# A change to a kernel

A Trainium2 kernel in Tile for eight cores. Each change is traced through the code before it is run; then its result is given, and at the end why.

## The inputs

From the reference program:

~~~python
kernel_name = 'mk_adaln_d1_jaxref_r4_4d9074'
~~~

The reference program's inputs, by name, type and shape, before any split over the cores:

~~~text
L0_attn_x: bfloat16 [4, 1024, 256]
L0_attn_Wq: bfloat16 [256, 256]
L0_attn_Wv: bfloat16 [256, 256]
L0_attn_Wo: bfloat16 [256, 256]
L0_attn_Wg: bfloat16 [256, 256]
L0_attn_beta: bfloat16 [16]
L0_attn_ln_gamma: bfloat16 [256]
L0_attn_ln_beta: bfloat16 [256]
L0_ffn_Wg: bfloat16 [256, 8]
L0_ffn_bg: bfloat16 [8]
L0_ffn_W1: bfloat16 [8, 256, 1024]
L0_ffn_b1: bfloat16 [8, 1024]
L0_ffn_W2: bfloat16 [8, 1024, 256]
L0_ffn_b2: bfloat16 [8, 256]
L0_c: bfloat16 [4, 256]
L0_wmod: bfloat16 [256, 1536]
~~~

## The kernel

This version passes the check below. Parts that the changes do not touch are left out, as marked.

~~~python
import numpy as np
import concourse.bass as bass
from concourse import mybir
from concourse.kernels.custom_comms.operand import get_peer_info
from concourse.libnrt import PhysicalAddress, logical_to_physical_core_id
BF = mybir.dt.bfloat16
F32 = mybir.dt.float32
I32 = mybir.dt.int32
U32 = mybir.dt.uint32
I16 = mybir.dt.int16
ALU = mybir.AluOpType
ACT = mybir.ActivationFunctionType
AX = mybir.AxisListType
D = 256
NT = 4
E = 8
FF = 1024
N0 = 160
NR = N0 - 128
BS = 64
NOV = 3
NBX = 12
W = E * N0
BIG = 512.0
CAP = 1229.0
GROUPS = [list(range(8))]
PIECES = ((0,), (1,), (2,), (3,))
def _rank_pa(arm, r):
    phys = logical_to_physical_core_id(arm.logical - arm.logical % 8 + r, arm.node_id_4)
    return PhysicalAddress.from_phys(phys, node_id=arm.node_id_4)
def input_shard_spec():
    return {
        "L0_attn_x": (("core_a", "core_b"), None, None),
        "L0_c": (("core_a", "core_b"), None),
    }
# ... lines 36 to 38 left out
    ident = np.eye(128)
    ut = (p[:, None] < p[None, :]).astype(np.float64)
    ones = np.ones((128, 128))
    cd = np.eye(128) - 1.0 / 256
    co = np.full((128, 128), -1.0 / 256)
# ... lines 44 to 59 left out
def kernel(tc, ins, outs):
    nc = tc.nc
    V, S, G, T = nc.vector, nc.scalar, nc.gpsimd, nc.tensor
# ... lines 63 to 69 left out
    with ExitStack() as st:
        cp = st.enter_context(tc.tile_pool(name="const", bufs=1))
        wp = st.enter_context(tc.tile_pool(name="work", bufs=3))
        sta = ExitStack()
        ap = sta.enter_context(tc.tile_pool(name="att", bufs=1))
        ps = sta.enter_context(tc.tile_pool(name="ps", bufs=6, space=bass.MemoryType.PSUM))
        psm = sta.enter_context(tc.tile_pool(name="psm", bufs=1, space=bass.MemoryType.PSUM))
        cnt_i = [0]
        cur = [cp]
        def sb(shape, dt=F32, name=None, pool=None):
            pool = pool or cur[0]
            cnt_i[0] += 1
            return pool.tile(shape, dt, name=(name or "t") + str(cnt_i[0]))
        def pst(shape, dt=F32):
            cnt_i[0] += 1
            return ps.tile(shape, dt, tag="g", name="g" + str(cnt_i[0]))
        warm = sb([128, 1], F32, "warm")
        V.memset(warm[:], 0.0)
        S.activation(out=warm[:], in_=warm[:], func=ACT.Gelu_apprx_tanh)
        x_prev = sb([128, NT, D], BF, "xp")
        nc.scalar.dma_start(out=x_prev[:], in_=x_in[0, 0:512, :].rearrange("(i p) d -> p i d", p=128))
        bet16 = sb([16, 1], BF, "b16")
        nc.scalar.dma_start(out=bet16[:], in_=ins["L0_attn_beta"].rearrange("(p o) -> p o", o=1))
        ccol = sb([128, 2], BF, "cc")
        nc.scalar.dma_start(out=ccol[:], in_=ins["L0_c"][0, :].rearrange("(k p) -> p k", p=128))
        x_own = sb([128, NT, D], BF, "xo")
        nc.sync.dma_start(out=x_own[:], in_=x_in[0, bass.ds(half * 512, 512), :].rearrange("(i p) d -> p i d", p=128))
        base = sb([128, 768], BF, "base")
        nc.sync.dma_start(out=base[:], in_=base_d[:, :])
        ident, ut, ones = base[:, 0:128], base[:, 128:256], base[:, 256:384]
        cd, co = base[:, 384:512], base[:, 512:640]
        ranku = base[:, 640:768]
        cur[0] = ap
        wmod = sb([128, 2, 1536], BF, "wmod")
        wmv = ins["L0_wmod"].rearrange("(k p) d -> p k d", p=128)
        nc.sync.dma_start(out=wmod[:, :, 0:768], in_=wmv[:, :, 0:768])
        wnat = {}
        for nm in ("Wv", "Wg", "Wq"):
            wnat[nm] = sb([128, 2, D], BF, nm)
            nc.sync.dma_start(out=wnat[nm][:], in_=ins["L0_attn_" + nm].rearrange("(k p) d -> p k d", p=128))
        nc.sync.dma_start(out=wmod[:, :, 768:1536], in_=wmv[:, :, 768:1536])
        wnat["Wo"] = sb([128, 2, D], BF, "Wo")
        nc.sync.dma_start(out=wnat["Wo"][:], in_=ins["L0_attn_Wo"].rearrange("(k p) d -> p k d", p=128))
        cur[0] = cp
        onesf = sb([128, 512], F32, "onesf")
        G.memset(onesf[:], 1.0)
# ... lines 116 to 119 left out
        G.iota(hsi[:], [[1, 16], [0, 16]], base=0, channel_multiplier=-1)
        G.tensor_scalar(out=hs[:], in0=hsi[:], scalar1=0.0, scalar2=None, op0=ALU.is_equal)
        sel16 = hs[:].rearrange("h a b -> h (a b)")
        gbcol = sb([128, 2, 2], BF, "gb")
        nc.sync.dma_start(out=gbcol[:, 0, :], in_=ins["L0_attn_ln_gamma"].rearrange("(k p) -> p k", p=128))
        nc.sync.dma_start(out=gbcol[:, 1, :], in_=ins["L0_attn_ln_beta"].rearrange("(k p) -> p k", p=128))
        core = sb([128, 192], F32, "core")
        nc.sync.dma_start(out=core[:], in_=core_d[bass.ds(pid, 1), :, :].rearrange("o p f -> (o p) f"))
# ... lines 128 to 144 left out
        onecol = sb([128, 1], BF, "onec")
        G.memset(onecol[:], 1.0 / 256)
        def rstd_of(var_ap, n, eng=G, floor=False):
            ve = sb([128, n], F32, "ve")
            if floor:
                eng.tensor_scalar(out=ve[:], in0=var_ap, scalar1=0.0, scalar2=1e-5, op0=ALU.max, op1=ALU.add)
            else:
                eng.tensor_scalar(out=ve[:], in0=var_ap, scalar1=1e-5, scalar2=None, op0=ALU.add)
            r = sb([128, n], F32, "rs")
            G.tensor_tensor(out=r[:], in0=ve[:], in1=mhalf[:, 0:n], op=ALU.pow)
            return r
        def stats(xs):
            stt = sb([128, NT, 6], F32, "st")
            mv = sb([128, NT, 2], F32, "mv")
            for i in range(NT):
                V.bn_stats(out=stt[:, i, :], in_=xs[:, i, :])
                V.bn_aggr(out=mv[:, i, :], in_=stt[:, i, :])
            return mv
        def normalize(xs, mean, r):
            nmr = sb([128, NT], F32, "nmr")
            V.scalar_tensor_tensor(out=nmr[:], in0=mean, scalar=-1.0, in1=r[:], op0=ALU.mult, op1=ALU.mult)
            xn_ = sb([128, NT, D], BF, "xn")
            for i in (0, 2, 1, 3):
                if i < 2:
                    V.tensor_scalar(out=xn_[:, i, :], in0=xs[:, i, :], scalar1=r[:, i : i + 1], scalar2=nmr[:, i : i + 1], op0=ALU.mult, op1=ALU.add)
                else:
                    S.activation(out=xn_[:, i, :], in_=xs[:, i, :], func=ACT.Identity, scale=r[:, i : i + 1], bias=nmr[:, i : i + 1])
            return xn_
        def transpose_rows(xn_, scale, bias):
            hT_ = sb([128, 2, 512], BF, "hT")
            for k in range(2):
                tp_ = pst([128, 512], BF)
                for i in range(NT):
                    T.transpose(tp_[:, i * 128 : (i + 1) * 128], xn_[:, i, k * 128 : (k + 1) * 128], ident)
                if k == 0:
                    S.activation(out=hT_[:, k, :], in_=tp_[:], func=ACT.Identity, scale=scale[:, k : k + 1], bias=bias[:, k : k + 1])
                else:
                    V.tensor_scalar(out=hT_[:, k, :], in0=tp_[:], scalar1=scale[:, k : k + 1], scalar2=bias[:, k : k + 1], op0=ALU.mult, op1=ALU.add)
            return hT_
        def tanh(out, in_, scale):
            S.activation(out=out, in_=in_, func=ACT.Tanh, scale=scale)
        cur[0] = ap
        lam16 = sb([16, 1], F32, "l16")
        tanh(lam16[:], bet16[:], 0.5)
        tcol = sb([128, 2], F32, "tc")
        tanh(tcol[:], ccol[:], 0.5)
        mv = stats(x_own)
        r1 = rstd_of(mv[:, :, 1], NT, V)
        V.tensor_scalar(out=lam16[:], in0=lam16[:], scalar1=0.5, scalar2=0.5, op0=ALU.mult, op1=ALU.add)
        s2 = sb([128, 2], F32, "s2")
        V.scalar_tensor_tensor(out=s2[:], in0=tcol[:], scalar=1.0, in1=ccol[:], op0=ALU.add, op1=ALU.mult)
        sc = sb([128, 2], BF, "sc")
        S.activation(out=sc[:], in_=s2[:], func=ACT.Copy, scale=0.5)
        pwr = sb([16, 512], BF, "pwr")
        V.memset(pwr[:, 511:512], 1.0)
        V.tensor_tensor_scan(out=pwr[:, 0:511][:, ::-1], data0=lam16[:].to_broadcast([16, 511]), data1=onesf[0:16, 1:512], initial=1.0, op0=ALU.mult, op1=ALU.mult)
        wt_ps = pst([128, NT, 16], BF)
        for i in range(NT):
            T.transpose(wt_ps[:, i, :], pwr[:, i * 128 : (i + 1) * 128], ident[0:16, 0:16])
        mvp = stats(x_prev)
        rp = rstd_of(mvp[:, :, 1], NT, V)
        nmp = sb([128, NT], F32, "nmp")
        V.tensor_scalar(out=nmp[:], in0=mvp[:, :, 0], scalar1=-1.0, scalar2=None, op0=ALU.mult)
        wt = sb([128, 3, NT, 16], BF, "wt")
        S.copy(out=wt[:, 0], in_=wt_ps[:])
        xn = normalize(x_own, mv[:, :, 0], r1)
        mcol = sb([128, 12], F32, "mcol", cp)
        mc_ps = psm.tile([128, 12], F32, name="mc_ps", tag="sm")
        def modcols(blks):
            for blk in blks:
                for k in range(2):
                    T.matmul(mc_ps[:, blk : blk + 1], lhsT=wmod[:, k, blk * 128 : (blk + 1) * 128], rhs=sc[:, k : k + 1], start=(k == 0), stop=(k == 1))
            b0, b1_ = blks[0], blks[-1] + 1
            V.tensor_copy(out=mcol[:, b0:b1_], in_=mc_ps[:, b0:b1_])
        modcols(range(0, 6))
        V.tensor_scalar(out=mcol[:, 2:4], in0=mcol[:, 2:4], scalar1=1.0, scalar2=None, op0=ALU.add)
        sa, ca1 = mcol[:, 0:2], mcol[:, 2:4]
        sbt, cb1 = mcol[:, 6:8], mcol[:, 8:10]
        wT = {}
        def wtrans(nm):
            wT[nm] = sb([128, 2, D], BF, nm + "T")
            tp = pst([128, 2, D], BF)
            for k in range(2):
                for m in range(2):
                    T.transpose(tp[:, k, m * 128 : (m + 1) * 128], wnat[nm][:, m, k * 128 : (k + 1) * 128], ident)
            S.copy(out=wT[nm][:], in_=tp[:])
        for nm in ("Wv", "Wg", "Wq"):
            wtrans(nm)
        lamc = sb([128, 2], F32, "lamc", cp)
        lm_ps = psm.tile([128, 2], F32, name="lm_ps", tag="sm2")
        for j in range(2):
            T.matmul(lm_ps[:, j : j + 1], lhsT=sel16[:, j * 128 : (j + 1) * 128], rhs=lam16[:], start=True, stop=True)
        S.copy(out=lamc[:], in_=lm_ps[:])
        V.tensor_tensor(out=wt[:, 1], in0=wt_ps[:], in1=rp[:].unsqueeze(2).to_broadcast([128, NT, 16]), op=ALU.mult)
        V.tensor_tensor(out=wt[:, 2], in0=wt[:, 1], in1=nmp[:].unsqueeze(2).to_broadcast([128, NT, 16]), op=ALU.mult)
        hT = transpose_rows(xn, ca1, sa)
        def proj(nm, j):
            o = pst([128, 512])
            for k in range(2):
                T.matmul(o[:], lhsT=wT[nm][:, k, j * 128 : (j + 1) * 128], rhs=hT[:, k, :], start=(k == 0), stop=(k == 1))
            return o
        hp_ps = psm.tile([128, 48], F32, name="hp_ps", tag="sm2")
        for k in range(2):
            for i in range(NT):
                T.matmul(hp_ps[:, k * 16 : (k + 1) * 16], lhsT=x_prev[:, i, k * 128 : (k + 1) * 128], rhs=wt[:, 1, i, :], start=(i == 0), stop=False)
            for i in range(NT):
                T.matmul(hp_ps[:, k * 16 : (k + 1) * 16], lhsT=ones, rhs=wt[:, 2, i, :], start=False, stop=(i == NT - 1))
        for i in range(NT):
            T.matmul(hp_ps[:, 32:48], lhsT=ones, rhs=wt[:, 0, i, :], start=(i == 0), stop=(i == NT - 1))
        hp = sb([128, 2, 16], BF, "hp")
        saw = sb([128, 2, 16], F32, "saw")
        for k in range(2):
            S.activation(out=saw[:, k, :], in_=hp_ps[:, 32:48], func=ACT.Copy, scale=sa[:, k : k + 1])
            V.scalar_tensor_tensor(out=hp[:, k, :], in0=hp_ps[:, k * 16 : (k + 1) * 16], scalar=ca1[:, k : k + 1], in1=saw[:, k, :], op0=ALU.mult, op1=ALU.add)
        v_ps = [proj("Wv", 0), proj("Wv", 1)]
        cv_ps = psm.tile([128, 2, 16], F32, name="cv_ps", tag="sm2")
        for j in range(2):
            for k in range(2):
                T.matmul(cv_ps[:, j, :], lhsT=wT["Wv"][:, k, j * 128 : (j + 1) * 128], rhs=hp[:, k, :], start=(k == 0), stop=(k == 1))
        carry = sb([128, 2], F32, "carry")
        cvm = sb([128, 2, 16], F32, "cvm")
        for j in range(2):
            V.scalar_tensor_tensor(out=cvm[:, j, :], in0=cv_ps[:, j, :], scalar=1.0, in1=core[:, j * 16 : (j + 1) * 16], op0=ALU.mult, op1=ALU.mult, accum_out=carry[:, j : j + 1])
        state = sb([128, 2, 512], BF, "state")
        y = sb([128, 2, 512], BF, "y")
        gate = sb([128, 2, 512], BF, "gate")
        qs = sb([128, 2, 512], BF, "qs")
        th = sb([128, 2, 512], BF, "th")
        gsb = sb([128, 2, 512], BF, "gsb")
        for j in range(2):
            g_ps = proj("Wg", j)
            tanh(th[:, j, :], g_ps[:], 0.5)
            S.copy(out=gsb[:, j, :], in_=g_ps[:])
            G.tensor_tensor(out=th[:, j, :], in0=th[:, j, :], in1=gsb[:, j, :], op=ALU.mult)
            G.tensor_tensor(out=gate[:, j, :], in0=th[:, j, :], in1=gsb[:, j, :], op=ALU.add)
        for j in range(2):
            V.tensor_tensor_scan(out=state[:, j, :], data0=lamc[:, j : j + 1].to_broadcast([128, 512]), data1=v_ps[j][:], initial=carry[:, j : j + 1], op0=ALU.mult, op1=ALU.add)
            q_ps = proj("Wq", j)
            S.copy(out=qs[:, j, :], in_=q_ps[:])
            V.tensor_tensor(out=y[:, j, :], in0=state[:, j, :], in1=qs[:, j, :], op=ALU.mult)
        yc_ps = []
        z = sb([128, 2, 512], BF, "z")
        yc2 = sb([128, 2, 512], BF, "yc2")
        for j in range(2):
            yc = pst([128, 512])
            for k in range(2):
                T.matmul(yc[:], lhsT=(cd if k == j else co), rhs=y[:, k, :], start=(k == 0), stop=(k == 1))
            S.activation(out=yc2[:, j, :], in_=yc[:], func=ACT.Square)
            yc_ps.append(yc)
        for j in range(2):
            V.tensor_tensor(out=z[:, j, :], in0=gate[:, j, :], in1=yc_ps[j][:], op=ALU.mult)
        modcols(range(6, 10))
        V.tensor_scalar(out=mcol[:, 8:10], in0=mcol[:, 8:10], scalar1=1.0, scalar2=None, op0=ALU.add)
        gac = sb([128, 3, 2], F32, "gac")
        G.tensor_scalar(out=gac[:, 0, :], in0=mcol[:, 4:6], scalar1=0.0, scalar2=2.0, op0=ALU.is_ge, op1=ALU.mult)
        G.tensor_scalar(out=gac[:, 0, :], in0=gac[:, 0, :], scalar1=-1.0, scalar2=None, op0=ALU.add)
        G.tensor_tensor(out=gac[:, 1, :], in0=gac[:, 0, :], in1=mcol[:, 4:6], op=ALU.mult)
        G.tensor_scalar(out=gac[:, 1, :], in0=gac[:, 1, :], scalar1=0.25, scalar2=0.5, op0=ALU.max, op1=ALU.mult)
        G.tensor_tensor(out=gac[:, 2, :], in0=gac[:, 0, :], in1=gac[:, 1, :], op=ALU.mult)
        wos = sb([128, 2, D], BF, "wos")
        for m in range(2):
            G.tensor_scalar(out=wos[:, m, :], in0=wnat["Wo"][:, m, :], scalar1=gac[:, 2, m : m + 1], scalar2=None, op0=ALU.mult)
        wogb = sb([128, 2, 2, D], BF, "wogb")
        gbf = sb([128, 2, 2], F32, "gbf")
        G.tensor_copy(out=gbf[:], in_=gbcol[:])
        tp = pst([128, 2, D], BF)
        for k in range(2):
            for m in range(2):
                T.transpose(tp[:, k, m * 128 : (m + 1) * 128], wos[:, m, k * 128 : (k + 1) * 128], ident)
        for w in range(2):
            for k in range(2):
                S.activation(out=wogb[:, w, k, :], in_=tp[:, k, :], func=ACT.Copy, scale=gbf[:, w, k : k + 1])
        var_ps = psm.tile([128, NT], F32, name="var_ps", tag="sm")
        for i in range(NT):
            for k in range(2):
                T.matmul(var_ps[:, i : i + 1], lhsT=yc2[:, k, i * 128 : (i + 1) * 128], rhs=onecol[:], start=(k == 0), stop=(k == 1))
        r2 = rstd_of(var_ps[:], NT, V)
        x1 = sb([128, NT, D], F32, "x1", cp)
        xs = sb([128, 2, NT], F32, "xs")
        junk = sb([128, D], F32, "junk")
        for i in range(NT):
            cps = pst([128, D])
            T.matmul(cps[:], lhsT=ident, rhs=x_own[:, i, :], start=True, stop=False)
            for k in range(2):
                T.matmul(cps[:], lhsT=gate[:, k, i * 128 : (i + 1) * 128], rhs=wogb[:, 1, k, :], start=False, stop=(k == 1))
            csb = wp.tile([128, D], F32, name="csb", bufs=4)
            S.copy(out=csb[:], in_=cps[:])
            aps = pst([128, D])
            for k in range(2):
                T.matmul(aps[:], lhsT=z[:, k, i * 128 : (i + 1) * 128], rhs=wogb[:, 0, k, :], start=(k == 0), stop=(k == 1))
            V.scalar_tensor_tensor(out=x1[:, i, :], in0=aps[:], scalar=r2[:, i : i + 1], in1=csb[:], op0=ALU.mult, op1=ALU.add, accum_out=xs[:, 0, i : i + 1])
            S.activation(out=junk[:], in_=x1[:, i, :], func=ACT.Square, accum_out=xs[:, 1, i : i + 1])
        cur[0] = cp
        mean2 = sb([128, NT], F32, "mean2")
        V.tensor_scalar(out=mean2[:], in0=xs[:, 0, :], scalar1=1.0 / 256, scalar2=None, op0=ALU.mult)
        msq = sb([128, NT], F32, "msq")
        V.scalar_tensor_tensor(out=msq[:], in0=xs[:, 0, :], scalar=1.0 / 65536, in1=xs[:, 0, :], op0=ALU.mult, op1=ALU.mult)
        var2 = sb([128, NT], F32, "var2")
        V.scalar_tensor_tensor(out=var2[:], in0=xs[:, 1, :], scalar=1.0 / 256, in1=msq[:], op0=ALU.mult, op1=ALU.subtract)
        r3 = rstd_of(var2[:], NT, G, True)
        xn2 = normalize(x1, mean2[:], r3)
        h2T = transpose_rows(xn2, cb1, sbt)
        lg_ps = psm.tile([128, NT, E], F32, name="lg_ps", tag="sm")
        for i in range(NT):
            for k in range(2):
                T.matmul(lg_ps[:, i, :], lhsT=h2T[:, k, i * 128 : (i + 1) * 128], rhs=wr[:, k, :], start=(k == 0), stop=False)
            T.matmul(lg_ps[:, i, :], lhsT=ones, rhs=bg[:], start=False, stop=True)
        mx = sb([128, NT, 8], F32, "mx")
        mi = sb([128, NT, 8], U32, "mi")
# ... lines 354 to 357 left out
        oh = sb([128, NT, 2, E], BF, "oh")
        io8 = small[:, 0:8].unsqueeze(1).unsqueeze(1).to_broadcast([128, NT, 2, E])
        V.tensor_tensor(out=oh[:], in0=mi[:, :, 0:2].unsqueeze(3).to_broadcast([128, NT, 2, E]), in1=io8, op=ALU.is_equal)
        sel = sb([128, NT, E], BF, "sel")
        V.tensor_tensor(out=sel[:], in0=oh[:, :, 0, :], in1=oh[:, :, 1, :], op=ALU.add)
        re_ps = psm.tile([128, NT + 1, E], F32, name="re_ps", tag="sm2")
        for i in range(NT):
            for j in range(i + 1):
                T.matmul(re_ps[:, i, :], lhsT=(ranku if j == i else ones), rhs=sel[:, j, :], start=(j == 0), stop=(j == i))
        for j in range(NT):
            T.matmul(re_ps[:, NT, :], lhsT=ones, rhs=sel[:, j, :], start=(j == 0), stop=(j == NT - 1))
        rank = sb([128, NT + 1, E], F32, "rank")
        V.tensor_copy(out=rank[:], in_=re_ps[:])
        n8 = rank[:, NT, :]
        tot_ps = psm.tile([128, 16], F32, name="tot_ps", tag="sm")
        for i in range(NT):
            T.matmul(tot_ps[:], lhsT=ones, rhs=oh[:, i].rearrange("p k e -> p (k e)"), start=(i == 0), stop=(i == NT - 1))
        tot = sb([128, 16], F32, "tot")
        S.copy(out=tot[:], in_=tot_ps[:])
        scb = sb([128, 2, 128], BF, "scb")
        G.tensor_copy(out=scb[:], in_=sc[:].unsqueeze(2).to_broadcast([128, 2, 128]))
        mr_ps = pst([128, D])
        for k in range(2):
            T.matmul(mr_ps[:], lhsT=scb[:, k, :], rhs=wmod[:, k, 1280:1536], start=(k == 0), stop=(k == 1))
        gbx = sb([128, 3, D], F32, "gbx")
        S.copy(out=gbx[:, 0, :], in_=mr_ps[:])
        G.tensor_scalar(out=gbx[:, 1, :], in0=gbx[:, 0, :], scalar1=0.0, scalar2=2.0, op0=ALU.is_ge, op1=ALU.mult)
        G.tensor_scalar(out=gbx[:, 1, :], in0=gbx[:, 1, :], scalar1=-1.0, scalar2=None, op0=ALU.add)
        G.tensor_tensor(out=gbx[:, 2, :], in0=gbx[:, 1, :], in1=gbx[:, 0, :], op=ALU.mult)
        G.tensor_scalar(out=gbx[:, 2, :], in0=gbx[:, 2, :], scalar1=0.25, scalar2=None, op0=ALU.max)
        G.tensor_tensor(out=gbx[:, 0, :], in0=gbx[:, 2, :], in1=gbx[:, 1, :], op=ALU.mult)
        gbrow = gbx[:, 0, :]
        b1c = sb([128, E, 8], F32, "b1c")
        b1p = pst([128, 64], BF)
        T.transpose(b1p[:], b1n[:], ident[0:64, 0:64])
        S.copy(out=b1c[:].rearrange("p e f -> p (e f)"), in_=b1p[:])
        sta.close()
        pacc = st.enter_context(tc.tile_pool(name="pacc", bufs=1, space=bass.MemoryType.PSUM))
        pg = st.enter_context(tc.tile_pool(name="pg", bufs=1, space=bass.MemoryType.PSUM))
        ph = st.enter_context(tc.tile_pool(name="ph", bufs=2, space=bass.MemoryType.PSUM))
        py = st.enter_context(tc.tile_pool(name="py", bufs=2, space=bass.MemoryType.PSUM))
        pq = st.enter_context(tc.tile_pool(name="pq", bufs=1, space=bass.MemoryType.PSUM))
        xgp = st.enter_context(tc.tile_pool(name="xgp", bufs=5))
        htp = st.enter_context(tc.tile_pool(name="htp", bufs=5))
# ... lines 402 to 411 left out
        def build(e):
            Ps[e] = xgp.tile([128, NT, N0], BF, name="P")
            for i in range(NT):
                eng = G if i == 3 and e > 0 else V
                eng.tensor_scalar(out=Ps[e][:, i, :], in0=iota[:, 0:N0], scalar1=rank[:, i, e : e + 1], scalar2=None, op0=ALU.is_equal)
        def gather(key, pv, n):
            gp = pg.tile([128, 2, N0], F32, name="gp")
            xg = xgp.tile([128, 2, N0], BF, name="xg")
            for k in range(2):
                for i in range(NT):
                    T.matmul(gp[:, k, 0:n], lhsT=xn2[:, i, k * 128 : (k + 1) * 128], rhs=pv(i), start=(k + i == 0), stop=(i == NT - 1), skip_group_check=True)
                    yield
                V.tensor_scalar(out=xg[:, k, 0:n], in0=gp[:, k, 0:n], scalar1=cb1[:, k : k + 1], scalar2=sbt[:, k : k + 1], op0=ALU.mult, op1=ALU.add)
            xgs[key] = xg
        def up(xg, n, w, bias, out):
            for f in range(8):
                if f % 3 == 0:
                    h_ps = ph.tile([128, 3, N0], F32, name="h_ps")
                for k in range(2):
                    T.matmul(h_ps[:, f % 3, 0:n], lhsT=w(k, f), rhs=xg[:, k, 0:n], start=(f % 3 + k == 0), stop=(k == 1), skip_group_check=True)
                S.activation(out=out(f), in_=h_ps[:, f % 3, 0:n], func=ACT.Gelu_apprx_tanh, bias=bias(f))
                yield
        def run(*gens):
            gens = list(gens)
            while gens:
                for g in list(gens):
                    if next(g, 0) == 0:
                        gens.remove(g)
# ... lines 440 to 442 left out
        build(1)
        nreg = [None]
        ex, inc = sb([128, E], F32, "ex"), sb([128, E], F32, "inc")
        eji = sb([128, NBX + 1], I32, "eji")
# ... lines 447 to 452 left out
        def oregs():
            cmpn = sb([128, E, 8], F32, "cmpn")
            V.tensor_tensor(out=cmpn[:], in0=n8.unsqueeze(2).to_broadcast([128, E, 8]), in1=small[:, 8:16].unsqueeze(1).to_broadcast([128, E, 8]), op=ALU.is_gt)
            nb = sb([128, E], F32, "nb")
            V.tensor_reduce(out=nb[:], in_=cmpn[:], op=ALU.add, axis=AX.X)
            V.tensor_tensor_scan(out=inc[:], data0=onesf[:, 0:8], data1=nb[:], initial=0.0, op0=ALU.mult, op1=ALU.add)
            V.tensor_tensor(out=ex[:], in0=inc[:], in1=nb[:], op=ALU.subtract)
            jio = small[:, 16 : 16 + NBX].unsqueeze(2).to_broadcast([128, NBX, E])
# ... lines 461 to 476 left out
        def bsl(j):
            j = min(j, NOV)
            return slice(j * BS, (j + 1) * BS)
        def oprep(j, onehot, rows_):
            t1 = wp.tile([128, NT, E], F32, name="t1")
            V.tensor_tensor(out=t1[:], in0=rows_, in1=onehot.unsqueeze(1).to_broadcast([128, NT, E]), op=ALU.mult)
            V.tensor_reduce(out=oc[:, :, j], in_=t1[:], op=ALU.add, axis=AX.X)
            if j < NOV:
                V.tensor_scalar(out=oc[:, :, j], in0=oc[:, :, j], scalar1=-64.0 * j, scalar2=None, op0=ALU.add)
            t2 = wp.tile([128, 8, E], F32, name="t2")
            V.tensor_tensor(out=t2[:], in0=b1c[:].rearrange("p e f -> p f e"), in1=onehot.unsqueeze(1).to_broadcast([128, 8, E]), op=ALU.mult)
            V.tensor_reduce(out=b1o[:, j, :], in_=t2[:], op=ALU.add, axis=AX.X)
            for i in range(NT):
                V.tensor_scalar(out=Po[:, i, bsl(j)], in0=iota[:, N0 : N0 + BS], scalar1=oc[:, i, j : j + 1], scalar2=None, op0=ALU.is_equal)
        acc_ps = pacc.tile([128, NT, D], F32, name="acc_ps", tag="acc")
        Gt = sb([128, NT, E], BF, "Gt")
        b2g = sb([8, D], BF, "b2g")
        G.tensor_tensor(out=b2g[:], in0=b2[:], in1=gbrow[0:8, :], op=ALU.mult)
        def capacity():
# ... lines 496 to 502 left out
            cu_ps = pq.tile([128, NT + 2, 16], F32, name="cu_ps", tag="ct")
            def ohr(i):
                return oh[:, i, :, :].rearrange("p k e -> p (k e)")
# ... lines 506 to 524 left out
            gT_ps = pq.tile([8, 512], BF, name="gT_ps", tag="ct")
# ... lines 526 to 531 left out
        def ctile(pv, n, out):
            ct_ps = pq.tile([128, 512], BF, name="ct_ps", tag="ct")
            for i in range(NT):
                T.transpose(ct_ps[0:n, i * 128 : (i + 1) * 128], pv(i), ident)
                if i % 2:
                    yield
            ct = wp.tile([128, 512], BF, name="ct")
            V.tensor_copy(out=ct[0:n, :], in_=ct_ps[0:n, :])
            out.append(ct)
        def combine(ct, n, y):
            for i in range(NT):
                T.matmul(acc_ps[:, i, :], lhsT=ct[0:n, i * 128 : (i + 1) * 128], rhs=y[0:n, :], start=False, stop=False, skip_group_check=True)
                yield
        def main_down(e):
            o = []
            yield from ctile(lambda i: Ps[e][:, i, 0:128], 128, o)
            yp = py.tile([128, 264], F32, name="yp")
            for i in range(NT):
                T.matmul(yp[:, 256:257], lhsT=Ps[e][:, i, 0:128], rhs=Gt[:, i, e : e + 1], start=(i == 0), stop=(i == NT - 1), skip_group_check=True)
            gs = wp.tile([128, 1], F32, name="gs")
# ... lines 552 to 556 left out
            y = wp.tile([128, D], BF, name="ye")
# ... lines 558 to 560 left out
        def cols_down(pv, parts, n, gate):
            o = []
            yield from ctile(pv, n, o)
            yt_ps = py.tile([128, 264], F32, name="yp")
# ... lines 565 to 574 left out
            yt = wp.tile([128, 2, 128], BF, name="yt")
# ... lines 576 to 578 left out
            yr_ps = pq.tile([128, D], BF, name="yr_ps", tag="ct")
            for m in range(2):
                T.transpose(yr_ps[0:c, m * 128 : (m + 1) * 128], yt[:, m, 0:c], ident)
            y = wp.tile([128, D], BF, name="ye")
# ... lines 583 to 586 left out
        def obl_down(grp, w2f):
# ... lines 588 to 590 left out
            def gate(ps_):
                gv = ps_[0:n, 256:264]
                for i in range(NT):
                    T.matmul(gv, lhsT=Po[:, i, c0 : c0 + n], rhs=Gt[:, i, :], start=False, stop=(i == NT - 1), skip_group_check=True)
                gs = wp.tile([128, 1], F32, name="gs")
                gm = wp.tile([128, E], F32, name="gm")
                for q, j in enumerate(grp):
                    r = slice(q * BS, (q + 1) * BS)
                    V.scalar_tensor_tensor(out=gm[r, :], in0=ps_[r, 256:264], scalar=1.0, in1=oe[r, j, :], op0=ALU.mult, op1=ALU.mult, accum_out=gs[r, :])
                return gs
            return cols_down(lambda i: Po[:, i, c0 : c0 + n], parts, n, gate)
        def rem_down(g):
            es = range(4 * g, 4 * g + 4)
            parts = [(lambda f, x=x: hts[x][:, f, 128:N0], NR, lambda f, m, x=x: w2[:, x, f, m * 128 : (m + 1) * 128]) for x in es]
            def gate(ps_):
                for i in range(NT):
                    T.matmul(ps_[:, 256:260], lhsT=Pr[:, i, g * 128 : (g + 1) * 128], rhs=Gt[:, i, 4 * g : 4 * g + 4], start=False, stop=(i == NT - 1), skip_group_check=True)
                gs = wp.tile([128, 1], F32, name="gs")
                gm = wp.tile([128, E], F32, name="gm")
                V.scalar_tensor_tensor(out=gm[:, 0:4], in0=ps_[:, 256:260], scalar=1.0, in1=small[:, 28:32], op0=ALU.mult, op1=ALU.mult, accum_out=gs[:])
                return gs
            return cols_down(lambda i: Pr[:, i, g * 128 : (g + 1) * 128], parts, 128, gate)
        def w1s(j, k, f):
            return w1o[:, j, k, f * 128 : (f + 1) * 128]
        def w2s(j, f, m):
            return w2o[:, j, f, m * 128 : (m + 1) * 128]
        def main_up(e):
            hts[e] = htp.tile([128, 8, N0], BF, name="ht")
            return up(xgs.pop(e), N0, lambda k, f: w1[:, e, k, f * 128 : (f + 1) * 128], lambda f: b1c[:, e, f : f + 1], lambda f: hts[e][:, f, :])
        def o_up(j, w1f):
            return up(xgs.pop(8 + j), BS, lambda k, f: w1f(j, k, f), lambda f: b1o[:, j, f : f + 1], lambda f: hto[:, f, bsl(j)])
        def o_gather(j):
            return gather(8 + j, lambda i: Po[:, i, bsl(j)], BS)
        units = [0, 1, 2, 3, 4, 8, 5, 9, 6, 10, 7]
        side = []
        def pull(n):
            while n > 0 and side:
                if next(side[0], 0) == 0:
                    side.pop(0)
                else:
                    n -= 1
# ... lines 632 to 667 left out
        with tc.If(nreg[0] > NOV):
# ... lines 669 to 672 left out
            with tc.For_i(0, nreg[0] - NOV):
                lej = wp.tile([128, E], F32, name="lej")
                V.tensor_scalar(out=lej[:], in0=incj[:], scalar1=0.0, scalar2=None, op0=ALU.is_le)
                ejf = wp.tile([128, 1], F32, name="ejf")
                V.tensor_reduce(out=ejf[:], in_=lej[:], op=ALU.add, axis=AX.X)
                ejx = wp.tile([128, 1], I32, name="ejx")
# ... lines 679 to 719 left out
~~~

## The check

Each version is built for the chip and then run in the instruction-level simulator with its race detector on. The run must end, and the outputs must be finite and agree with the reference within bounds. A version can fail by a data race, a semaphore race, a deadlock, NaN or inf, wrong values, a read of memory that it has not written, or a refusal by the build. The simulator fills memory that was never written with NaN and refuses most reads of bytes that still belong to an earlier tile. Tile gives a tile its slot at its first write; tiles of one tag take their slots in the order in which the code first writes them, while other ready work may be reordered; a deadlock over slots is found when the kernel is built. The race detector takes semaphore waits and drains, with what follows from them, as order. Queue order serves between TensorE's matmuls and transposes, except in the row-tile case below; on another engine it does not order a compute instruction's write after an earlier compute instruction's read, whatever the distance. It also counts as data races, when nothing orders them, two engines on one PSUM bank and 32-partition quadrant, reads included; two matmuls from different row tiles of one tiling mode into one bank and quadrant; and two Pool instructions in which different Q7 cores both read or both write the same 16 partitions, the cores being counted from each operand's start partition. A wait on an engine's compute instruction covers its earlier compute instructions. Most reads of SBUF or PSUM bytes last written under another tensor's name are refused, padding included.

## Change 1, to the kernel above

~~~diff
--- before.py
+++ after.py
@@ -160,141 +160,130 @@
                 V.bn_stats(out=stt[:, i, :], in_=xs[:, i, :])
                 V.bn_aggr(out=mv[:, i, :], in_=stt[:, i, :])
             return mv
-        def normalize(xs, mean, r):
-            nmr = sb([128, NT], F32, "nmr")
-            V.scalar_tensor_tensor(out=nmr[:], in0=mean, scalar=-1.0, in1=r[:], op0=ALU.mult, op1=ALU.mult)
-            xn_ = sb([128, NT, D], BF, "xn")
-            for i in (0, 2, 1, 3):
-                if i < 2:
-                    V.tensor_scalar(out=xn_[:, i, :], in0=xs[:, i, :], scalar1=r[:, i : i + 1], scalar2=nmr[:, i : i + 1], op0=ALU.mult, op1=ALU.add)
-                else:
-                    S.activation(out=xn_[:, i, :], in_=xs[:, i, :], func=ACT.Identity, scale=r[:, i : i + 1], bias=nmr[:, i : i + 1])
-            return xn_
-        def transpose_rows(xn_, scale, bias):
-            hT_ = sb([128, 2, 512], BF, "hT")
-            for k in range(2):
-                tp_ = pst([128, 512], BF)
-                for i in range(NT):
-                    T.transpose(tp_[:, i * 128 : (i + 1) * 128], xn_[:, i, k * 128 : (k + 1) * 128], ident)
-                if k == 0:
-                    S.activation(out=hT_[:, k, :], in_=tp_[:], func=ACT.Identity, scale=scale[:, k : k + 1], bias=bias[:, k : k + 1])
-                else:
-                    V.tensor_scalar(out=hT_[:, k, :], in0=tp_[:], scalar1=scale[:, k : k + 1], scalar2=bias[:, k : k + 1], op0=ALU.mult, op1=ALU.add)
-            return hT_
         def tanh(out, in_, scale):
             S.activation(out=out, in_=in_, func=ACT.Tanh, scale=scale)
         cur[0] = ap
+        ET = mybir.EngineType
+        man = st.enter_context(ExitStack())
+        man.enter_context(tc.manual_schedule(engines={ET.DVE, ET.Activation, ET.Pool, ET.PE}))
+        def affine(out, in_, a_, b_, eng=V):
+            eng.tensor_scalar(out=out, in0=in_, scalar1=a_, scalar2=b_, op0=ALU.mult, op1=ALU.add)
         lam16 = sb([16, 1], F32, "l16")
         tanh(lam16[:], bet16[:], 0.5)
         tcol = sb([128, 2], F32, "tc")
         tanh(tcol[:], ccol[:], 0.5)
-        mv = stats(x_own)
-        r1 = rstd_of(mv[:, :, 1], NT, V)
-        V.tensor_scalar(out=lam16[:], in0=lam16[:], scalar1=0.5, scalar2=0.5, op0=ALU.mult, op1=ALU.add)
-        s2 = sb([128, 2], F32, "s2")
-        V.scalar_tensor_tensor(out=s2[:], in0=tcol[:], scalar=1.0, in1=ccol[:], op0=ALU.add, op1=ALU.mult)
-        sc = sb([128, 2], BF, "sc")
-        S.activation(out=sc[:], in_=s2[:], func=ACT.Copy, scale=0.5)
+        affine(lam16[:], lam16[:], 0.5, 0.5)
         pwr = sb([16, 512], BF, "pwr")
         V.memset(pwr[:, 511:512], 1.0)
         V.tensor_tensor_scan(out=pwr[:, 0:511][:, ::-1], data0=lam16[:].to_broadcast([16, 511]), data1=onesf[0:16, 1:512], initial=1.0, op0=ALU.mult, op1=ALU.mult)
+        xps = sb([128, 2, NT], F32, "xps")
+        junk = sb([128, D], F32, "junk")
+        def psums(i):
+            S.activation(out=junk[:], in_=x_prev[:, i, :], func=ACT.Copy, accum_out=xps[:, 0, i : i + 1])
+            S.activation(out=junk[:], in_=x_prev[:, i, :], func=ACT.Square, accum_out=xps[:, 1, i : i + 1])
+        psums(0)
+        s2 = sb([128, 2], F32, "s2")
+        V.scalar_tensor_tensor(out=s2[:], in0=tcol[:], scalar=1.0, in1=ccol[:], op0=ALU.add, op1=ALU.mult)
+        mv = stats(x_own)
+        psums(1)
+        sc = sb([128, 2], BF, "sc")
+        S.activation(out=sc[:], in_=s2[:], func=ACT.Copy, scale=0.5)
         wt_ps = pst([128, NT, 16], BF)
         for i in range(NT):
             T.transpose(wt_ps[:, i, :], pwr[:, i * 128 : (i + 1) * 128], ident[0:16, 0:16])
-        mvp = stats(x_prev)
-        rp = rstd_of(mvp[:, :, 1], NT, V)
-        nmp = sb([128, NT], F32, "nmp")
-        V.tensor_scalar(out=nmp[:], in0=mvp[:, :, 0], scalar1=-1.0, scalar2=None, op0=ALU.mult)
+        r1 = rstd_of(mv[:, :, 1], NT, V)
+        psums(2)
         wt = sb([128, 3, NT, 16], BF, "wt")
-        S.copy(out=wt[:, 0], in_=wt_ps[:])
-        xn = normalize(x_own, mv[:, :, 0], r1)
+        psums(3)
         mcol = sb([128, 12], F32, "mcol", cp)
         mc_ps = psm.tile([128, 12], F32, name="mc_ps", tag="sm")
-        def modcols(blks):
+        def modmm(blks):
             for blk in blks:
                 for k in range(2):
                     T.matmul(mc_ps[:, blk : blk + 1], lhsT=wmod[:, k, blk * 128 : (blk + 1) * 128], rhs=sc[:, k : k + 1], start=(k == 0), stop=(k == 1))
-            b0, b1_ = blks[0], blks[-1] + 1
-            V.tensor_copy(out=mcol[:, b0:b1_], in_=mc_ps[:, b0:b1_])
-        modcols(range(0, 6))
+        modmm(range(0, 6))
+        V.tensor_copy(out=mcol[:, 0:6], in_=mc_ps[:, 0:6])
         V.tensor_scalar(out=mcol[:, 2:4], in0=mcol[:, 2:4], scalar1=1.0, scalar2=None, op0=ALU.add)
         sa, ca1 = mcol[:, 0:2], mcol[:, 2:4]
         sbt, cb1 = mcol[:, 6:8], mcol[:, 8:10]
+        msp = sb([128, NT], F32, "msp")
+        V.scalar_tensor_tensor(out=msp[:], in0=xps[:, 0, :], scalar=1.0 / 65536, in1=xps[:, 0, :], op0=ALU.mult, op1=ALU.mult)
         wT = {}
+        wtp = {}
         def wtrans(nm):
             wT[nm] = sb([128, 2, D], BF, nm + "T")
-            tp = pst([128, 2, D], BF)
+            wtp[nm] = pst([128, 2, D], BF)
             for k in range(2):
                 for m in range(2):
-                    T.transpose(tp[:, k, m * 128 : (m + 1) * 128], wnat[nm][:, m, k * 128 : (k + 1) * 128], ident)
-            S.copy(out=wT[nm][:], in_=tp[:])
-        for nm in ("Wv", "Wg", "Wq"):
-            wtrans(nm)
-        lamc = sb([128, 2], F32, "lamc", cp)
+                    T.transpose(wtp[nm][:, k, m * 128 : (m + 1) * 128], wnat[nm][:, m, k * 128 : (k + 1) * 128], ident)
+        def wevac(nm):
+            S.copy(out=wT[nm][:], in_=wtp[nm][:])
+        wtrans("Wv")
+        wevac("Wv")
+        wtrans("Wg")
+        nmr = sb([128, NT], F32, "nmr")
+        V.scalar_tensor_tensor(out=nmr[:], in0=mv[:, :, 0], scalar=-1.0, in1=r1[:], op0=ALU.mult, op1=ALU.mult)
+        xn = sb([128, NT, D], BF, "xn")
+        def norm(xs_, i, out, r, nm):
+            if i < 2:
+                V.tensor_scalar(out=out[:, i, :], in0=xs_[:, i, :], scalar1=r[:, i : i + 1], scalar2=nm[:, i : i + 1], op0=ALU.mult, op1=ALU.add)
+            else:
+                S.activation(out=out[:, i, :], in_=xs_[:, i, :], func=ACT.Identity, scale=r[:, i : i + 1], bias=nm[:, i : i + 1])
+        for i in range(NT):
+            norm(x_own, i, xn, r1, nmr)
+        varp = sb([128, NT], F32, "varp")
+        V.scalar_tensor_tensor(out=varp[:], in0=xps[:, 1, :], scalar=1.0 / 256, in1=msp[:], op0=ALU.mult, op1=ALU.subtract)
+        rp = rstd_of(varp[:], NT, V, True)
         lm_ps = psm.tile([128, 2], F32, name="lm_ps", tag="sm2")
         for j in range(2):
             T.matmul(lm_ps[:, j : j + 1], lhsT=sel16[:, j * 128 : (j + 1) * 128], rhs=lam16[:], start=True, stop=True)
-        S.copy(out=lamc[:], in_=lm_ps[:])
+        wtrans("Wq")
+        def transpose_rows(xn_, scale, bias):
+            hT_ = sb([128, 2, 512], BF, "hT")
+            tps = [pst([128, 512], BF), pst([128, 512], BF)]
+            for k in range(2):
+                for i in range(NT):
+                    T.transpose(tps[k][:, i * 128 : (i + 1) * 128], xn_[:, i, k * 128 : (k + 1) * 128], ident)
+            S.activation(out=hT_[:, 0, :], in_=tps[0][:], func=ACT.Identity, scale=scale[:, 0:1], bias=bias[:, 0:1])
+            V.tensor_scalar(out=hT_[:, 1, :], in0=tps[1][:], scalar1=scale[:, 1:2], scalar2=bias[:, 1:2], op0=ALU.mult, op1=ALU.add)
+            return hT_
         V.tensor_tensor(out=wt[:, 1], in0=wt_ps[:], in1=rp[:].unsqueeze(2).to_broadcast([128, NT, 16]), op=ALU.mult)
+        nmp = sb([128, NT], F32, "nmp")
+        V.tensor_scalar(out=nmp[:], in0=xps[:, 0, :], scalar1=-1.0 / 256, scalar2=None, op0=ALU.mult)
+        V.tensor_copy(out=wt[:, 0], in_=wt_ps[:])
         V.tensor_tensor(out=wt[:, 2], in0=wt[:, 1], in1=nmp[:].unsqueeze(2).to_broadcast([128, NT, 16]), op=ALU.mult)
         hT = transpose_rows(xn, ca1, sa)
+        hp_ps = psm.tile([128, 48], F32, name="hp_ps", tag="sm2")
+        for i in range(NT):
+            T.matmul(hp_ps[:, 32:48], lhsT=ones, rhs=wt[:, 0, i, :], start=(i == 0), stop=(i == NT - 1))
+        for k in range(2):
+            for i in range(NT):
+                T.matmul(hp_ps[:, k * 16 : (k + 1) * 16], lhsT=x_prev[:, i, k * 128 : (k + 1) * 128], rhs=wt[:, 1, i, :], start=(i == 0), stop=False)
+            for i in range(NT):
+                T.matmul(hp_ps[:, k * 16 : (k + 1) * 16], lhsT=ones, rhs=wt[:, 2, i, :], start=False, stop=(i == NT - 1))
+        lamc = sb([128, 2], F32, "lamc", cp)
+        hp = sb([128, 2, 16], BF, "hp")
+        saw = sb([128, 2, 16], F32, "saw")
+        for k in range(2):
+            V.tensor_scalar(out=saw[:, k, :], in0=hp_ps[:, 32:48], scalar1=sa[:, k : k + 1], scalar2=None, op0=ALU.mult)
+        for k in range(2):
+            V.scalar_tensor_tensor(out=hp[:, k, :], in0=hp_ps[:, k * 16 : (k + 1) * 16], scalar=ca1[:, k : k + 1], in1=saw[:, k, :], op0=ALU.mult, op1=ALU.add)
         def proj(nm, j):
             o = pst([128, 512])
             for k in range(2):
                 T.matmul(o[:], lhsT=wT[nm][:, k, j * 128 : (j + 1) * 128], rhs=hT[:, k, :], start=(k == 0), stop=(k == 1))
             return o
-        hp_ps = psm.tile([128, 48], F32, name="hp_ps", tag="sm2")
-        for k in range(2):
-            for i in range(NT):
-                T.matmul(hp_ps[:, k * 16 : (k + 1) * 16], lhsT=x_prev[:, i, k * 128 : (k + 1) * 128], rhs=wt[:, 1, i, :], start=(i == 0), stop=False)
-            for i in range(NT):
-                T.matmul(hp_ps[:, k * 16 : (k + 1) * 16], lhsT=ones, rhs=wt[:, 2, i, :], start=False, stop=(i == NT - 1))
-        for i in range(NT):
-            T.matmul(hp_ps[:, 32:48], lhsT=ones, rhs=wt[:, 0, i, :], start=(i == 0), stop=(i == NT - 1))
-        hp = sb([128, 2, 16], BF, "hp")
-        saw = sb([128, 2, 16], F32, "saw")
-        for k in range(2):
-            S.activation(out=saw[:, k, :], in_=hp_ps[:, 32:48], func=ACT.Copy, scale=sa[:, k : k + 1])
-            V.scalar_tensor_tensor(out=hp[:, k, :], in0=hp_ps[:, k * 16 : (k + 1) * 16], scalar=ca1[:, k : k + 1], in1=saw[:, k, :], op0=ALU.mult, op1=ALU.add)
-        v_ps = [proj("Wv", 0), proj("Wv", 1)]
-        cv_ps = psm.tile([128, 2, 16], F32, name="cv_ps", tag="sm2")
+        wevac("Wg")
+        v_ps = [proj("Wv", 0)]
+        cv_ps = psm.tile([128, 2, 16], F32, name="cv_ps", tag="sm")
         for j in range(2):
             for k in range(2):
                 T.matmul(cv_ps[:, j, :], lhsT=wT["Wv"][:, k, j * 128 : (j + 1) * 128], rhs=hp[:, k, :], start=(k == 0), stop=(k == 1))
+        v_ps.append(proj("Wv", 1))
         carry = sb([128, 2], F32, "carry")
         cvm = sb([128, 2, 16], F32, "cvm")
         for j in range(2):
             V.scalar_tensor_tensor(out=cvm[:, j, :], in0=cv_ps[:, j, :], scalar=1.0, in1=core[:, j * 16 : (j + 1) * 16], op0=ALU.mult, op1=ALU.mult, accum_out=carry[:, j : j + 1])
-        state = sb([128, 2, 512], BF, "state")
-        y = sb([128, 2, 512], BF, "y")
-        gate = sb([128, 2, 512], BF, "gate")
-        qs = sb([128, 2, 512], BF, "qs")
-        th = sb([128, 2, 512], BF, "th")
-        gsb = sb([128, 2, 512], BF, "gsb")
-        for j in range(2):
-            g_ps = proj("Wg", j)
-            tanh(th[:, j, :], g_ps[:], 0.5)
-            S.copy(out=gsb[:, j, :], in_=g_ps[:])
-            G.tensor_tensor(out=th[:, j, :], in0=th[:, j, :], in1=gsb[:, j, :], op=ALU.mult)
-            G.tensor_tensor(out=gate[:, j, :], in0=th[:, j, :], in1=gsb[:, j, :], op=ALU.add)
-        for j in range(2):
-            V.tensor_tensor_scan(out=state[:, j, :], data0=lamc[:, j : j + 1].to_broadcast([128, 512]), data1=v_ps[j][:], initial=carry[:, j : j + 1], op0=ALU.mult, op1=ALU.add)
-            q_ps = proj("Wq", j)
-            S.copy(out=qs[:, j, :], in_=q_ps[:])
-            V.tensor_tensor(out=y[:, j, :], in0=state[:, j, :], in1=qs[:, j, :], op=ALU.mult)
-        yc_ps = []
-        z = sb([128, 2, 512], BF, "z")
-        yc2 = sb([128, 2, 512], BF, "yc2")
-        for j in range(2):
-            yc = pst([128, 512])
-            for k in range(2):
-                T.matmul(yc[:], lhsT=(cd if k == j else co), rhs=y[:, k, :], start=(k == 0), stop=(k == 1))
-            S.activation(out=yc2[:, j, :], in_=yc[:], func=ACT.Square)
-            yc_ps.append(yc)
-        for j in range(2):
-            V.tensor_tensor(out=z[:, j, :], in0=gate[:, j, :], in1=yc_ps[j][:], op=ALU.mult)
-        modcols(range(6, 10))
-        V.tensor_scalar(out=mcol[:, 8:10], in0=mcol[:, 8:10], scalar1=1.0, scalar2=None, op0=ALU.add)
         gac = sb([128, 3, 2], F32, "gac")
         G.tensor_scalar(out=gac[:, 0, :], in0=mcol[:, 4:6], scalar1=0.0, scalar2=2.0, op0=ALU.is_ge, op1=ALU.mult)
         G.tensor_scalar(out=gac[:, 0, :], in0=gac[:, 0, :], scalar1=-1.0, scalar2=None, op0=ALU.add)
@@ -302,47 +291,96 @@
         G.tensor_scalar(out=gac[:, 1, :], in0=gac[:, 1, :], scalar1=0.25, scalar2=0.5, op0=ALU.max, op1=ALU.mult)
         G.tensor_tensor(out=gac[:, 2, :], in0=gac[:, 0, :], in1=gac[:, 1, :], op=ALU.mult)
         wos = sb([128, 2, D], BF, "wos")
+        gbf = sb([128, 2, 2], F32, "gbf")
+        G.tensor_copy(out=gbf[:], in_=gbcol[:])
+        state = sb([128, 2, 512], BF, "state")
+        y = sb([128, 2, 512], BF, "y")
+        gate = sb([128, 2, 512], BF, "gate")
+        qs = sb([128, 2, 512], BF, "qs")
+        th = sb([128, 2, 512], BF, "th")
+        gsb = sb([128, 512], BF, "gsb")
+        S.copy(out=lamc[:], in_=lm_ps[:])
+        wevac("Wq")
+        def scan(j):
+            V.tensor_tensor_scan(out=state[:, j, :], data0=lamc[:, j : j + 1].to_broadcast([128, 512]), data1=v_ps[j][:], initial=carry[:, j : j + 1], op0=ALU.mult, op1=ALU.add)
+        scan(0)
+        scan(1)
+        g_ps = [proj("Wg", 0)]
+        q_ps = [proj("Wq", 0)]
+        tanh(th[:, 0, :], g_ps[0][:], 0.5)
+        S.copy(out=gsb[:], in_=g_ps[0][:])
+        G.tensor_tensor(out=th[:, 0, :], in0=th[:, 0, :], in1=gsb[:], op=ALU.mult)
+        G.tensor_tensor(out=gate[:, 0, :], in0=th[:, 0, :], in1=gsb[:], op=ALU.add)
         for m in range(2):
             G.tensor_scalar(out=wos[:, m, :], in0=wnat["Wo"][:, m, :], scalar1=gac[:, 2, m : m + 1], scalar2=None, op0=ALU.mult)
+        S.copy(out=qs[:, 0, :], in_=q_ps[0][:])
+        q_ps.append(proj("Wq", 1))
+        g_ps.append(proj("Wg", 1))
+        S.copy(out=qs[:, 1, :], in_=q_ps[1][:])
+        tanh(th[:, 1, :], g_ps[1][:], 0.5)
+        for j in range(2):
+            V.tensor_tensor(out=y[:, j, :], in0=state[:, j, :], in1=qs[:, j, :], op=ALU.mult)
+        V.scalar_tensor_tensor(out=gate[:, 1, :], in0=th[:, 1, :], scalar=1.0, in1=g_ps[1][:], op0=ALU.add, op1=ALU.mult)
+        modmm(range(6, 10))
+        z = sb([128, 2, 512], BF, "z")
+        yc2 = sb([128, 2, 512], BF, "yc2")
+        yc_ps = [pst([128, 512]), pst([128, 512])]
+        for k in range(2):
+            for j in range(2):
+                T.matmul(yc_ps[j][:], lhsT=(cd if k == j else co), rhs=y[:, k, :], start=(k == 0), stop=(k == 1))
         wogb = sb([128, 2, 2, D], BF, "wogb")
-        gbf = sb([128, 2, 2], F32, "gbf")
-        G.tensor_copy(out=gbf[:], in_=gbcol[:])
+        for j in range(2):
+            S.activation(out=yc2[:, j, :], in_=yc_ps[j][:], func=ACT.Square)
         tp = pst([128, 2, D], BF)
         for k in range(2):
             for m in range(2):
                 T.transpose(tp[:, k, m * 128 : (m + 1) * 128], wos[:, m, k * 128 : (k + 1) * 128], ident)
-        for w in range(2):
+        var_ps = psm.tile([128, NT], F32, name="var_ps", tag="sm2")
+        for i in range(NT):
+            for k in range(2):
+                T.matmul(var_ps[:, i : i + 1], lhsT=yc2[:, k, i * 128 : (i + 1) * 128], rhs=onecol[:], start=(k == 0), stop=(k == 1))
+        V.tensor_copy(out=mcol[:, 6:10], in_=mc_ps[:, 6:10])
+        V.tensor_scalar(out=mcol[:, 8:10], in0=mcol[:, 8:10], scalar1=1.0, scalar2=None, op0=ALU.add)
+        for j in range(2):
+            V.tensor_tensor(out=z[:, j, :], in0=gate[:, j, :], in1=yc_ps[j][:], op=ALU.mult)
+        r2 = rstd_of(var_ps[:], NT, V)
+        for w in (1, 0):
             for k in range(2):
                 S.activation(out=wogb[:, w, k, :], in_=tp[:, k, :], func=ACT.Copy, scale=gbf[:, w, k : k + 1])
-        var_ps = psm.tile([128, NT], F32, name="var_ps", tag="sm")
-        for i in range(NT):
-            for k in range(2):
-                T.matmul(var_ps[:, i : i + 1], lhsT=yc2[:, k, i * 128 : (i + 1) * 128], rhs=onecol[:], start=(k == 0), stop=(k == 1))
-        r2 = rstd_of(var_ps[:], NT, V)
         x1 = sb([128, NT, D], F32, "x1", cp)
         xs = sb([128, 2, NT], F32, "xs")
-        junk = sb([128, D], F32, "junk")
-        for i in range(NT):
-            cps = pst([128, D])
-            T.matmul(cps[:], lhsT=ident, rhs=x_own[:, i, :], start=True, stop=False)
-            for k in range(2):
-                T.matmul(cps[:], lhsT=gate[:, k, i * 128 : (i + 1) * 128], rhs=wogb[:, 1, k, :], start=False, stop=(k == 1))
-            csb = wp.tile([128, D], F32, name="csb", bufs=4)
-            S.copy(out=csb[:], in_=cps[:])
-            aps = pst([128, D])
-            for k in range(2):
-                T.matmul(aps[:], lhsT=z[:, k, i * 128 : (i + 1) * 128], rhs=wogb[:, 0, k, :], start=(k == 0), stop=(k == 1))
-            V.scalar_tensor_tensor(out=x1[:, i, :], in0=aps[:], scalar=r2[:, i : i + 1], in1=csb[:], op0=ALU.mult, op1=ALU.add, accum_out=xs[:, 0, i : i + 1])
+        csb = sb([128, NT, D], F32, "csb")
+        cps, aps = [], []
+        for h_ in range(2):
+            cps.append(pst([128, 2, D]))
+            for i in range(2):
+                t_ = 2 * h_ + i
+                T.matmul(cps[h_][:, i, :], lhsT=ident, rhs=x_own[:, t_, :], start=True, stop=False)
+                for k in range(2):
+                    T.matmul(cps[h_][:, i, :], lhsT=gate[:, k, t_ * 128 : (t_ + 1) * 128], rhs=wogb[:, 1, k, :], start=False, stop=(k == 1))
+            S.copy(out=csb[:, 2 * h_ : 2 * h_ + 2, :], in_=cps[h_][:])
+        for h_ in range(2):
+            aps.append(pst([128, 2, D]))
+            for i in range(2):
+                t_ = 2 * h_ + i
+                for k in range(2):
+                    T.matmul(aps[h_][:, i, :], lhsT=z[:, k, t_ * 128 : (t_ + 1) * 128], rhs=wogb[:, 0, k, :], start=(k == 0), stop=(k == 1))
+        for i in range(NT):
+            V.scalar_tensor_tensor(out=x1[:, i, :], in0=aps[i // 2][:, i % 2, :], scalar=r2[:, i : i + 1], in1=csb[:, i, :], op0=ALU.mult, op1=ALU.add, accum_out=xs[:, 0, i : i + 1])
             S.activation(out=junk[:], in_=x1[:, i, :], func=ACT.Square, accum_out=xs[:, 1, i : i + 1])
         cur[0] = cp
-        mean2 = sb([128, NT], F32, "mean2")
-        V.tensor_scalar(out=mean2[:], in0=xs[:, 0, :], scalar1=1.0 / 256, scalar2=None, op0=ALU.mult)
         msq = sb([128, NT], F32, "msq")
         V.scalar_tensor_tensor(out=msq[:], in0=xs[:, 0, :], scalar=1.0 / 65536, in1=xs[:, 0, :], op0=ALU.mult, op1=ALU.mult)
+        mean2 = sb([128, NT], F32, "mean2")
+        V.tensor_scalar(out=mean2[:], in0=xs[:, 0, :], scalar1=-1.0 / 256, scalar2=None, op0=ALU.mult)
         var2 = sb([128, NT], F32, "var2")
         V.scalar_tensor_tensor(out=var2[:], in0=xs[:, 1, :], scalar=1.0 / 256, in1=msq[:], op0=ALU.mult, op1=ALU.subtract)
         r3 = rstd_of(var2[:], NT, G, True)
-        xn2 = normalize(x1, mean2[:], r3)
+        nm2 = sb([128, NT], F32, "nm2")
+        V.tensor_tensor(out=nm2[:], in0=mean2[:], in1=r3[:], op=ALU.mult)
+        xn2 = sb([128, NT, D], BF, "xn2")
+        for i in range(NT):
+            norm(x1, i, xn2, r3, nm2)
         h2T = transpose_rows(xn2, cb1, sbt)
         lg_ps = psm.tile([128, NT, E], F32, name="lg_ps", tag="sm")
         for i in range(NT):
@@ -374,6 +412,7 @@
             T.matmul(tot_ps[:], lhsT=ones, rhs=oh[:, i].rearrange("p k e -> p (k e)"), start=(i == 0), stop=(i == NT - 1))
         tot = sb([128, 16], F32, "tot")
         S.copy(out=tot[:], in_=tot_ps[:])
+        man.close()
         scb = sb([128, 2, 128], BF, "scb")
         G.tensor_copy(out=scb[:], in_=sc[:].unsqueeze(2).to_broadcast([128, 2, 128]))
         mr_ps = pst([128, D])
~~~

### Trace

**Step 1. Hunks, in order.**
- `normalize` and `transpose_rows` go. `tc.manual_schedule(engines={ET.DVE, ET.Activation, ET.Pool, ET.PE})` opens, as does an `affine` helper.
- `psums(i)` on ScalarE replaces `stats(x_prev)`; it writes `junk` and `xps`.
- `modcols` splits into `modmm` (PE, into `mc_ps`, tag "sm") and separate VectorE copies.
- `wtrans`/`wevac` split. `norm` is added, `transpose_rows` takes two "g" tiles at once, and `wt[:, 0]` moves to VectorE.
- The `hp_ps` (tag "sm2") matmuls are reordered, and `saw` moves to VectorE. The `lamc` copy is later.
- `cv_ps` moves from tag "sm2" to tag "sm".
- The gate, scan and q sections are reordered. `gsb` becomes `[128, 512]`, and `gate[:, 1]` is one VectorE op.
- `modmm(range(6, 10))` follows the projections, and `var_ps` moves from "sm" to "sm2".
- `cps`/`aps` become two `[128, 2, D]` tiles each, and `csb` becomes one tile in `ap`.
- `mean2` changes sign, `nm2` is added, and `man.close()` follows `tot`.

**Step 2. ScalarE statistics.** `psums` writes `xps[:, 0, i]` (sum) and `xps[:, 1, i]` (sum of squares) for i = 0..3, ahead of `msp` and `varp`. With 256 values, `msp` = sum²/65536 = mean², and `varp` = sumsq/256 − mean². `rstd_of(..., True)` floors it at 0 and adds 1e-5. `nmp` = −sum/256. These match the removed `bn_stats` values. The reused `junk` is a plain write-after-write that Tile tracks, so the values hold.

**Step 3. Gate arithmetic.** For j = 0: th·g, then + g. For j = 1: `(th + 1.0) * g_ps[1]`, the same function. That op has one PSUM operand (`g_ps[1]`) and one SBUF tensor, within VectorE's limit of one PSUM tensor input. The single `gsb` is written only for j = 0. No fault here.

**Step 4. Sign of `mean2`.** `mean2` = −sum/256 and `nm2` = `mean2`·`r3`. `norm` then forms x·r − mean·r, as before. The printed lines show no other reader of `mean2`.

**Step 5. Tag "g", six slots.** First writes on PE: `wt_ps`, Wv, Wg, Wq transposes, tps0, tps1 (six live). The seventh, `proj("Wv", 0)`, can take Wv's slot, because `wevac("Wv")` came early. The eighth can take Wg's, evacuated by `wevac("Wg")`, or that of `wt_ps`, last read by the VectorE `wt` ops. The next four are g0, q0, q1, g1. The slots they need come free through the tps evacuations, `wevac("Wq")` and the scans. yc0 and yc1 come next, then `tp`, which can take g0's slot after `tanh` and `S.copy`. Taken alone, this tag makes no cycle, provided the scans can run, and those need `carry`, hence `cv_ps`.

**Step 6. Tag "sm2", one slot.** `lm_ps` is written first, then `hp_ps`. Does the later `S.copy(out=lamc[:], in_=lm_ps[:])` wait on anything after `hp_ps`? Before it ScalarE runs the `norm` ops, the `hT_[:, 0, :]` activation and `wevac("Wg")`, each fed by PE transposes that precede `hp_ps`. VectorE's share, `mcol` and `nmr`, also precedes it. ScalarE therefore reaches the copy and the slot is freed. `var_ps` then waits for the VectorE reads of `hp_ps`, which come before the scans. This tag closes.

**Step 7. Tag "sm", one slot.** `psm` has `bufs=1`. The first two users in order of first write:
- `mc_ps`, at `modmm(range(0, 6))`: twelve matmuls (blocks 0..5, two k each), then `V.tensor_copy(out=mcol[:, 0:6], ...)`.
- `cv_ps = psm.tile([128, 2, 16], F32, name="cv_ps", tag="sm")`, first written right after `proj("Wv", 0)`.

Is `mc_ps` finished by then? No. `modmm(range(6, 10))` writes `mc_ps[:, 6:10]` much later, with eight more matmuls, and `V.tensor_copy(out=mcol[:, 6:10], in_=mc_ps[:, 6:10])` reads it after that. It is the same tile object; no second `psm.tile` call is made for it. A tile's release depends on all its accessors, so `mc_ps` holds the only "sm" slot until that last copy.

In the version before, `cv_ps` used "sm2", and the next "sm" tile, `var_ps`, was written only after `modcols(range(6, 10))`. The "sm" tag then had one live tile at a time.

**Step 8. Can the late accessors go ahead of `cv_ps`?** Their data would allow it: `sc` and the second half of `wmod` do not depend on `cv_ps`. But `ET.PE` and `ET.DVE` are in the `manual_schedule` set, and `man.close()` comes only after `tot`. The printed purpose of that context is to keep those engines in the written order. The PE queue is then:
1. `proj("Wv", 0)`
2. `cv_ps` j = 0, k = 0, which needs the "sm" slot
3. the rest of `cv_ps`, `proj("Wv", 1)`, Wg0, Wq0, Wq1, Wg1
4. `modmm(range(6, 10))`

Item 2 waits for the release of `mc_ps`, which waits for item 4, which sits behind item 2 on the same queue.

VectorE has the same cycle at greater length. The copy of `mcol[:, 6:10]` is behind `cvm`, which reads `cv_ps`, and behind `scan(0)`, which takes `initial=carry[:, 0:1]`. Even if PE were free to run `modmm(6..9)` early, the releasing copy on VectorE stands behind a consumer of `cv_ps`. No other "sm" slot exists: six banks for "g" plus "sm" and "sm2" make all eight.

**Step 9. Remaining places.** `cps[h_]` holds two groups per bank, run one after the other. The second `start=True` clears `has_written` bits but not data, as the Trainium skill's PSUM page says, and the first group is finished, so its sums stay. `yc_ps` interleaves two groups, but in separate tiles and so separate banks. `csb` is 4 × 256 × 4 B = 4096 B, equal to the four 1 KiB buffers it replaces, and `gsb` shrinks by 1 KiB. Legality and space raise nothing.

**Step 10. Forecast.** The only fault found is the slot cycle on "sm": `cv_ps` needs the slot of `mc_ps`, whose last accessors are placed after `cv_ps` on ordered PE and VectorE queues. It does not depend on timing, and it comes before any value is computed, because slots are assigned at build. The remaining doubt is whether the manual schedule could still move those accessors earlier. The expected result is a deadlock over slots reported by the build.

Verdict before the run: it deadlocks (chance of passing: 6 in 100).

### Result

The version deadlocked.

~~~text
concourse.bass_interp.DeadlockException: Deadlock detected!
Tile cv_ps_326 (needed by I-327, InstMatmult from kernel.py::281) is waiting for a slot of tag 'sm' of pool 'psm' (bufs=1); all of that tag's slots are held by mc_ps_224.
If the tiles on a line above must be live at the same time, raise bufs= for their tag or give some of them another tag.
Core 0, ins I-328, InstMatmult from kernel.py::281 deadlocked waiting for instruction I-327, InstMatmult from kernel.py::281 to start in instruction I-328
Core 0, ins I-329, InstMatmult from kernel.py::281 deadlocked waiting for instruction I-328, InstMatmult from kernel.py::281 to start in instruction I-329
Core 0, ins I-332, InstMatmult from kernel.py::274 deadlocked waiting for instruction I-330, InstMatmult from kernel.py::281 to start in instruction I-332
Core 0, ins I-333, InstMatmult from kernel.py::274 deadlocked waiting for instruction I-332, InstMatmult from kernel.py::274 to start in instruction I-333
Core 0, ins I-336, InstTensorScalarPtr from kernel.py::286 deadlocked waiting for instruction I-330, InstMatmult from kernel.py::281 to complete in instruction I-336
Core 0, ins I-336, InstTensorScalarPtr from kernel.py::286 deadlocked waiting for instruction I-328, InstMatmult from kernel.py::281 to complete in instruction I-336
Core 0, ins I-337, InstTensorScalarPtr from kernel.py::286 deadlocked waiting for instruction I-336, InstTensorScalarPtr f
~~~

## Trying a fix

Steps 7 and 8 found it: `cv_ps_326` (I-327, line 281) waits for tag 'sm', `bufs=1`, held by `mc_ps_224`; the I-336 waits repeat VectorE's side, before the message is cut. Tag "sm2" cures it: `hp_ps`, its previous holder, has its last reads before `cv_ps` anyway.

~~~diff
--- before.py
+++ after.py
@@ -276,5 +276,5 @@
         wevac("Wg")
         v_ps = [proj("Wv", 0)]
-        cv_ps = psm.tile([128, 2, 16], F32, name="cv_ps", tag="sm")
+        cv_ps = psm.tile([128, 2, 16], F32, name="cv_ps", tag="sm2")
         for j in range(2):
             for k in range(2):
~~~

The order on "sm2" becomes `lm_ps`, `hp_ps`, `cv_ps`, `var_ps`, `re_ps`. The matmuls into `cv_ps` already need `hp`, and `cvm` frees the slot before the scans that `var_ps` depends on. "sm" keeps `mc_ps` until its last copy, before `lg_ps`. No bank is added, and the six "g" slots close. The remaining risk is a hidden fault in the reordered code or in left-out lines. Chance of passing: 88 in 100.

The patched version passed the check.

The run confirms that the build goes through and the check passes with `cv_ps` on "sm2"; the patched version was not run on a chip. The patch cures the fault and adds next to no order: the first matmul into `cv_ps` reads only `hp[:, 0, :]`, and for the slot it now also waits for the VectorE op that writes `hp[:, 1, :]`, the last reader of `hp_ps`. The second matmul needs that op's result anyway, and `var_ps` already depends on `cvm` through the scans. It gives up one line of the change, the move of `cv_ps` to "sm". Writing `modmm(range(6, 10))` and its copy ahead of `cv_ps` is another place to mend, untested.

## Why change 1 failed

The message names `mc_ps` as the holder of the slot that `cv_ps` needs. The deciding rule, which it fits, is that a tile keeps its slot until its last access, and that under `tc.manual_schedule` a later access on the same queue is not moved ahead to free it.

On a chip. The build stops while the instructions are being ordered, so no program exists and nothing reaches a chip.

The trace in hindsight. The cause was found before the run. One detail in step 6 is false: "each fed by PE transposes that precede `hp_ps`". The ScalarE `norm` ops read `x_own`, `r1` and `nmr`, not a transpose; the other two named instructions do read transposes. Its finding still fits, since those inputs precede `hp_ps` as well, and the patched version, which adds `cv_ps` to "sm2", builds. Step 5 also wrongly counts the scans among what frees slots for g0, q0, q1 and g1: of the first six "g" tiles the two `v_ps` tiles reuse two slots, so the other four are enough, and the scans free slots only for later tiles. Step 8's words "The printed purpose of that context" are unsupported: only the call and its engines are printed, so the step rested on a reading of `manual_schedule`. The message bears that reading out and settles the doubt left in step 10.

To carry over. When a change moves a PSUM tile to another tag of a bufs=1 pool, or splits the use of a tile in two under a manual schedule, list every access to the tile holding that slot and check that none depends on the next tile's first write, through its data or through its place on an ordered queue. An access written after that first write is safe if it can still run before it: the copy of `lm_ps` on ScalarE is written after the first write of `hp_ps` and passes.
